# A change to a kernel

A Trainium2 kernel in raw Bass. Each change is traced through the code before it is run; then its result is given, and at the end why.

## The inputs

From the reference program:

~~~python
kernel_name = 'mk_gnn_resnorm_d4_gnn_r8_17ee26'
~~~

The reference program's inputs, by name, type and shape:

~~~text
x: float32 [6250, 64]
src: int32 [200000]
dst: int32 [200000]
edge_attr_32: float32 [200000, 32]
edge_attr_4: float32 [200000, 4]
edge_type_33: int32 [200000]
edge_type_64: int32 [200000]
L0_gnn_w1: float32 [32, 32]
L0_gnn_b1: float32 [32]
L0_gnn_w2: float32 [32, 1024]
L0_gnn_b2: float32 [1024]
L1_gnn_weight: float32 [8, 64, 64]
L1_gnn_w_comp: float32 [64, 8]
L1_gnn_loop_weight: float32 [64, 64]
L1_gnn_bias: float32 [64]
L2_gnn_weight: float32 [64, 64]
L2_gnn_bias: float32 [64]
L3_gnn_relation_emb: float32 [32, 64]
~~~

## The kernel

This version passes the check below. Parts that the changes do not touch are left out, as marked.

~~~python
from contextlib import ExitStack
import concourse.bass as bass
from concourse import mybir
ALU = mybir.AluOpType
ACT = mybir.ActivationFunctionType
F32 = mybir.dt.float32
I32 = mybir.dt.int32
U32 = mybir.dt.uint32
BF16 = mybir.dt.bfloat16
AX = mybir.AxisListType.X
P = 128
N, D, E = 6250, 64, 200000
# ... lines 13 to 15 left out
EP = 125
ET = E // EP
GS = 2 * P
BG = 8
BT = 2 * BG
NG = -(-(E + NC * (GS - 1)) // GS)
NB = -(-NG // BG)
NB += NB % 2
NG = NB * BG
NT = NG * 2
SLOTS = NG * GS
MUL, HID, SH, NBAS, NREL1 = 16, 32, 4, 8, 64
NREL3 = 32
RA = 48
R_SH, R_SRC, R_LANE, R_COEF = 32, 36, 37, 40
# ... lines 31 to 36 left out
CBITS = (NC - 1).bit_length()
PACK = 24 // CBITS
SEED = 2
class Chain:
    def __init__(self, eng, sem):
        self.eng, self.sem, self.n = eng, sem, 0
    def step(self, ins):
        self.n += 1
        ins.then_inc(self.sem, 1)
    def sync(self):
        self.eng.wait_ge(self.sem, self.n)
    def do(self, ins):
        self.step(ins)
        self.sync()
    def restart(self):
        self.eng.sem_clear(self.sem)
        self.n = 0
def hold(eng, turn, sem, val):
    eng.wait_ge(sem, val)
    eng.sem_inc(turn, 1)
def alloc(nc, ctx):
    def sb(name, shape, dt=F32):
        return ctx.enter_context(nc.sbuf_tensor(name, shape, dt))
    def ps(name, shape, dt=F32):
        return ctx.enter_context(nc.psum_tensor(name, shape, dt))
    def sem(name):
        return ctx.enter_context(nc.semaphore(name))
    return sb, ps, sem
def rank_phase(nc, g, x, src, dst, rec_a, rec_b):
    with ExitStack() as ctx:
        sb, ps, sem = alloc(nc, ctx)
# ... lines 68 to 73 left out
        acc = sb("acc", [EP, ET])
# ... lines 75 to 92 left out
        chain_s = sem("rank_chain")
# ... lines 94 to 99 left out
        block = ctx.enter_context(nc.Block())
        @block.gpsimd
        def _(pool):
            imprecise = dict(allow_small_or_imprecise_dtypes=True)
            pool.iota(g["row"][:, :], [[1, P]], base=0, channel_multiplier=0, **imprecise).then_inc(iota_done, 1)
            pool.iota(g["lane"][:, :], [[1, 1]], base=0, channel_multiplier=1, **imprecise).then_inc(iota_done, 1)
            pool.iota(gidx[:, :], [[1, NG]], base=0, channel_multiplier=0, **imprecise).then_inc(iota_done, 1)
            f = fill[:, :].rearrange("p (n r) -> p n r", r=RA)
            pool.memset(f[:, :, 0:R_LANE], 0.0).then_inc(fill_done, 1)
            pool.memset(f[:, :, R_LANE:R_LANE + 1], -1.0).then_inc(fill_done, 1)
            pool.memset(f[:, :, R_LANE + 1:RA], 0.0).then_inc(fill_done, 1)
            f = fill_b[:, :].rearrange("p (n r) -> p n r", r=RB)
            pool.memset(f[:, :, 0:1], -1.0).then_inc(fill_done, 1)
            pool.memset(f[:, :, 1:RB], 0.0).then_inc(fill_done, 1)
        @block.sync
        def _(sp):
# ... lines 116 to 123 left out
            ra = rec_a.rearrange("(p m n) r -> p m (n r)", p=P, n=13)
            rb = rec_b.rearrange("(p m n) r -> p m (n r)", p=P, n=13 * 8)
            m_a, m_b = per, per // 8
            with sp.Fori(0, m_a) as m:
                sp.dma_start(ra[:, bass.ds(m, 1), :], fill[:, :]).then_inc(filled, 16)
            with sp.Fori(0, m_b) as m:
                sp.dma_start(rb[:, bass.ds(m, 1), :], fill_b[:, :]).then_inc(filled, 16)
# ... lines 131 to 168 left out
                    ch.do(dve.tensor_scalar(mask[:, :], high[:, :], g["row"][0:EP, bass.ds(c, 1)], 0.0, ALU.is_equal, ALU.add,
                                            accum_out=count[:, bass.ds(c, 1)]))
# ... lines 171 to 193 left out
                ch.do(dve.scalar_tensor_tensor(out=g["map"][k][:, :], in0=four[:, :, 1], scalar=float(2 ** CBITS),
                                               in1=four[:, :, 0], op0=ALU.mult, op1=ALU.add))
                ch.restart()
                with dve.Fori(0, NC) as c:
                    ch.do(dve.tensor_scalar(mask[:, :], high[:, :], g["row"][0:EP, bass.ds(c, 1)], None, ALU.is_equal))
# ... lines 199 to 202 left out
def scatter_phase(nc, g, ea_t, ea4, type64, type33, w1, b1, w_comp, rec_a, rec_b):
    with ExitStack() as ctx:
        sb, ps, sem = alloc(nc, ctx)
        C = 16
        NBLK = ET // C
        W = C * EP
# ... lines 209 to 224 left out
        p_coef = [ps(f"p_coef{q}", [P, 512]) for q in range(2)]
# ... lines 226 to 231 left out
        chain_s = sem("s_chain")
        typed = sem("typed")
        hots = sem("hots")
# ... lines 235 to 237 left out
        turn = sem("s_turn")
        block = ctx.enter_context(nc.Block())
        @block.sync
        def _(sp):
# ... lines 242 to 245 left out
            with sp.Fori(0, NBLK // 2) as it:
                for q in range(2):
                    b = it * 2 + q
                    sp.wait_ge(edges_done, b + 1)
                    sp.dma_start(eat[q][0:HID, :], ea_t[:, bass.ds(b * W, W)]).then_inc(in_loaded[q], 16)
                    sp.dma_start(t64[q][:, :], type64[:, bass.ds(b * W, W)].broadcast_to([NREL1, W])).then_inc(in_loaded[q], 16)
                    sp.wait_ge(sent[q], it * (32 * C) + 16)
                    sp.dma_start(rec[q][:, :, R_SH:R_SH + SH], ea4[:, bass.ds(b * C, C), :]).then_inc(sh_loaded[q], 16)
# ... lines 254 to 271 left out
        def _(pe):
# ... lines 273 to 276 left out
            pe.sem_inc(edges_done, SEED)
            pe.sem_inc(deg_done, 1)
            with pe.Fori(0, NBLK // 2) as it:
                for q in range(2):
# ... lines 281 to 286 left out
                    for j in range(C):
                        ins = pe.matmul(p_coef[q][0:EP, j * NBAS:(j + 1) * NBAS], oht[q][:, j * EP:(j + 1) * EP], wcs[:, :],
                                        start=True, stop=True)
                    ins.then_inc(edges_done, 1)
                    hold(pe, turn, hots, b + 1)
                    for k in range(2):
                        for j in range(C):
                            ins = pe.matmul(p_deg[k][:, 0:NC], ohl[:, k, j, :], ohh[:, k, j, :], start=False,
                                            stop=False, skip_group_check=True)
                    ins.then_inc(deg_done, 1)
        @block.scalar
        def _(act):
            act.sem_inc(acted, 2 * SEED)
            with act.Fori(0, NBLK // 2) as it:
                for q in range(2):
                    b = it * 2 + q
                    hold(act, turn, edges_done, b + 1 + SEED)
                    hold(act, turn, sent[q], it * (32 * C) + 16)
                    act.activation(rec[q][:, :, 0:HID], p_hid[q][0:EP, :, :], ACT.Silu).then_inc(acted, 1)
                    act.activation(rec[q][:, :, R_COEF:RA], p_coef[q][0:EP, 0:C * NBAS].rearrange("p (c b) -> p c b", b=NBAS),
                                   ACT.Copy).then_inc(acted, 1)
        @block.vector
        def _(dve):
# ... lines 310 to 321 left out
            lane3 = g["row"][0:EP, :].unsqueeze(1).broadcast_to([EP, C, P])
            chunk3 = g["row"][0:EP, 0:NC].unsqueeze(1).broadcast_to([EP, C, NC])
            with dve.Fori(0, NBLK // 2) as it:
                for q in range(2):
# ... lines 326 to 347 left out
                    dve.sem_inc(hots, 1)
# ... lines 349 to 353 left out
def shared(g, names):
    for n in names:
        if n not in g["sems"]:
            g["sems"][n] = g["top"].enter_context(g["nc"].semaphore(n))
# ... lines 358 to 361 left out
        def _(sp):
            for s in sems:
                sp.sem_clear(s)
def bc(ap, shape):
    return ap.broadcast_to(shape)
def store_nodes(sp, table, src, width, done):
    full = (NC - 1) * P
    sp.dma_start(table[0:full, 0:width].rearrange("(c p) d -> p c d", p=P), src[:, 0:NC - 1, 0:width]).then_inc(done, 16)
    rest = min(table.shape[0] - full, P)
    sp.dma_start(table[full:full + rest, 0:width], src[0:rest, NC - 1, 0:width]).then_inc(done, 16)
def norm_phase(nc, g, upd, scale, table, tag, bias=None, relu=False):
    with ExitStack() as ctx:
        sb, ps, sem = alloc(nc, ctx)
        y = sb("y" + tag, [P, NC, D])
        stat = sb("stat" + tag, [P, 4, NC])
        stored = sem("stored" + tag) if table is not None else None
        both = shared(g, ("n_chain", "var_done", "root_done", "x_done"))
        chain_s, var_done, root_done, x_done = both
        ctx.callback(clear_shared, nc, both)
        block = ctx.enter_context(nc.Block())
# ... lines 382 to 404 left out
        def _(act):
            act.wait_ge(var_done, 1)
            act.activation(stat[:, 3, :], stat[:, 2, :], ACT.Sqrt).then_inc(root_done, 1)
        if table is not None:
            @block.sync
            def _(sp):
                sp.wait_ge(x_done, 1)
                store_nodes(sp, table, g["x"], D, stored)
                sp.wait_ge(stored, 32)
def times_phase(nc, g, src, weight, width, dst, tag, w=None):
    with ExitStack() as ctx:
        sb, ps, sem = alloc(nc, ctx)
        K = 7
# ... lines 418 to 423 left out
        both = shared(g, ("staged", "turn_done", "copied", "out_done", "kept", "t_turn"))
        staged, turn_done, copied, out_done, kept, turn = both
        ctx.callback(clear_shared, nc, both)
        block = ctx.enter_context(nc.Block())
        @block.sync
        def _(sp):
            if weight is not None:
                sp.dma_start(w[:, :], weight).then_inc(loaded, 16)
            else:
                sp.sem_inc(loaded, 16)
            sp.wait_ge(loaded, 16)
        @block.vector
        def _(dve):
            dve.sem_inc(kept, 1)
            with dve.Fori(0, NC // K) as i:
                hold(dve, turn, kept, i + 1)
                dve.tensor_copy(stage[:, :, :], src[:, bass.ds(i * K, K), 0:D]).then_inc(staged, 1)
                hold(dve, turn, out_done, i + 1)
                dve.tensor_copy(dst[:, bass.ds(i * K, K), 0:width],
                                p_out[:, 0:K * width].rearrange("p (k d) -> p k d", d=width)).then_inc(kept, 1)
        @block.tensor
        def _(pe):
            pe.wait_ge(loaded, 16)
            with pe.Fori(0, NC // K) as i:
                hold(pe, turn, staged, i + 1)
                for k in range(K):
                    ins = pe.transpose(p_turn[:, k, :], stage[:, k, :], g["ident"][:, :])
                ins.then_inc(turn_done, 1)
                hold(pe, turn, copied, i + 1)
                for k in range(K):
                    ins = pe.matmul(p_out[:, k * width:(k + 1) * width], turned[:, k, :], w[:, :], start=True, stop=True)
                ins.then_inc(out_done, 1)
        @block.scalar
        def _(act):
            with act.Fori(0, NC // K) as i:
                hold(act, turn, turn_done, i + 1)
                act.activation(turned[:, 0:K, :], p_turn[:, 0:K, :], ACT.Copy).then_inc(copied, 1)
def all_blocks(eng, blocks, body):
    with eng.Fori(0, blocks // 2 - 1) as it:
        for q in range(2):
            body(it * 2 + q, q, it, 2)
    for q in range(2):
        body(blocks - 2 + q, q, blocks // 2 - 1, 1 - q)
def chunks(eng, gmap, word):
    v = eng.value_load(gmap[0:1, bass.ds(word, 1)], min_val=0, max_val=2 ** (CBITS * PACK) - 1)
    regs = [eng.to_reg((v >> (CBITS * f)) & (2 ** CBITS - 1)) for f in range(PACK)]
    return [eng.bass.s_assert_within(eng.snap(r), 0, NC - 1,
                                     skip_runtime_bounds_check_because="the map's entries are made with a minimum with NC - 1")
            for r in regs]
def add_groups(dve, ch, chunk, acc, part):
    for k, c in enumerate(chunk):
        at = acc[:, bass.ds(c, 1), :]
        ch.do(dve.tensor_tensor(at, at, part(k), ALU.add))
def product_phase(nc, g, x, w2, b2, rec_a, acc):
    with ExitStack() as ctx:
        sb, ps, sem = alloc(nc, ctx)
# ... lines 480 to 488 left out
        idx = [sb(f"l0_idx{q}", [P, BT], U32) for q in range(2)]
        hot = [sb(f"l0_hot{q}", [P, BT, P]) for q in range(2)]
        xg = [sb(f"l0_xg{q}", [P, BT, D]) for q in range(2)]
# ... lines 492 to 499 left out
        p_sum = ps("l0_sum", [P, BG, D])
        loaded, rec_in = sem("l0_loaded"), [sem(f"rec_in{q}") for q in range(2)]
        gathered = [sem(f"l0_gathered{q}") for q in range(2)]
        turned, kept, rad_done, tile_done, msg_done, sum_done, rec_used, w_done, turn, chain_s, pc, feat_done, split_done, w_split, w_stacked, added = (
            sem("l0_" + n) for n in ("turned", "kept", "rad_done", "tile_done", "msg_done", "sum_done",
                                     "rec_used", "w_done", "turn", "chain", "pool_chain", "feat_done", "split_done", "w_split", "w_stacked", "added"))
        block = ctx.enter_context(nc.Block())
        ra = rec_a.rearrange("(n p k) r -> p n (k r)", p=P, k=2)
        @block.sync
        def _(sp):
# ... lines 510 to 515 left out
            with sp.Fori(0, NB // 2) as it:
                for q in range(2):
                    b = it * 2 + q
                    sp.wait_ge(rec_used, b + 1)
                    sp.dma_start(rec[q][:, :, :].rearrange("p (n k) r -> p n (k r)", k=2),
                                 ra[:, bass.ds(b * BG, BG), :]).then_inc(rec_in[q], 16)
        @block.gpsimd
        def _(pool):
# ... lines 524 to 529 left out
            with pool.Fori(0, NB // 2) as it:
                for q in range(2):
# ... lines 532 to 545 left out
                    ch.step(pool.tensor_copy(g["src_a"][:, bass.ds(b * BT, BT)], rec[q][:, :, R_SRC]))
                    ch.step(pool.tensor_copy(g["lane_a"][:, bass.ds(b * BT, BT)], rec[q][:, :, R_LANE]))
                    ch.sync()
                    for j in range(BT):
                        pool.indirect_dma_start(xg[q][:, j, :], None, x[:, :],
                                                bass.IndirectOffsetOnAxis(ap=idx[q][:, j:j + 1], axis=0)).then_inc(gathered[q], 16)
# ... lines 552 to 568 left out
        def _(act):
            act.sem_inc(kept, SEED)
            with act.Fori(0, NB) as b:
                for k in range(BT // 4):
                    hold(act, turn, turned, b * (BT // 4) + k + 1)
                    hold(act, turn, rad_done, b * BT + 4 * k + 1)
                    act.activation(hid_t[k % 2][:, :, :, :], p_turn[:, :, :, :], ACT.Copy).then_inc(kept, 1)
        @block.tensor
        def _(pe):
            pe.wait_ge(w_done, 1)
            pe.wait_ge(w_stacked, 6 * 16)
            pe.sem_inc(added, 1)
            pe.sem_inc(rad_done, 5)
            Q = BT // 4
            def turn_quad(b, q, k):
                hold(pe, turn, kept, b * Q + (k + SEED))
                for j in range(4):
                    for i in range(2):
                        ins = pe.transpose(p_turn[:, j, i, :], h_stack[q][:, 4 * k + j, i, :, :].rearrange("p a c -> p (a c)"),
                                           ident_b[:, :])
                ins.then_inc(turned, 1)
            def tile(b, j):
                hold(pe, turn, tile_done, b * BT + (j + 1))
                for i in range(2):
                    for h in range(2):
                        ins = pe.matmul(p_rad[j % 2][:, h * 512:(h + 1) * 512], hid_t[j // 4 % 2][:, j % 4, i, :],
                                        w_stack[i][:, h * 512:(h + 1) * 512], start=(i == 0), stop=(i == 1))
                ins.then_inc(rad_done, 1)
# ... lines 597 to 603 left out
            def body(b, q, it, left):
                for j in range(2, BT):
                    if j % 4 == 0:
                        hold(pe, turn, kept, b * Q + (j // 4 + 1 + SEED))
# ... lines 608 to 610 left out
                if left:
                    first_tiles(b + 1, 1 - q, it + q)
                hold(pe, turn, msg_done, b + 1)
                hold(pe, turn, added, b + 1)
                for j in range(BT):
                    ins = pe.matmul(p_sum[:, j // 2, :], hot[q][:, j, :], msg[:, j, :], start=(j % 2 == 0), stop=(j % 2 == 1))
                ins.then_inc(sum_done, 1)
            first_tiles(0, 0, 0)
            all_blocks(pe, NB, body)
        @block.vector
        def _(dve):
            ch = Chain(dve, chain_s)
            alpha = (2.0 * MUL) ** -0.5
            ch.step(dve.tensor_copy(ident_b[:, :], g["ident"][:, :]))
            ch.step(dve.memset(acc[:, :, :], 0.0))
            dve.wait_ge(loaded, 32)
            ch.step(dve.tensor_scalar(w2s[:, 0:MUL * MUL], w2s[:, 0:MUL * MUL], alpha, None, ALU.mult))
            ch.step(dve.tensor_scalar(w2s[:, MUL * MUL:COLS], w2s[:, MUL * MUL:COLS], alpha * 3.0 ** -0.5, None, ALU.mult))
# ... lines 629 to 634 left out
            ch.restart()
            dve.sem_inc(w_done, 1)
            lane3 = bc(g["row"][:, :].unsqueeze(1), [P, BT, P])
            dve.sem_inc(tile_done, SEED)
            dve.sem_inc(rec_used, SEED)
            def hots(q, trip):
                dve.wait_ge(rec_in[q], trip * 16 + 16)
                ch.step(dve.tensor_tensor(hot[q][:, :, :], lane3, bc(rec[q][:, :, R_LANE:R_LANE + 1], [P, BT, P]), ALU.is_equal))
            def products(b, q, j):
# ... lines 644 to 646 left out
                ch.step(dve.tensor_tensor(o[:, 0:48, :].rearrange("p (a w) u -> p a w u", a=3), w[:, 0:3],
                                          bc(f[:, j, 0:3, :].unsqueeze(2), [P, 3, MUL, MUL]), ALU.mult))
                ch.step(dve.tensor_tensor(o[:, 48:96, :].rearrange("p (w i) u -> p w i u", i=3),
                                          bc(w[:, 3].unsqueeze(2), [P, MUL, 3, MUL]),
                                          bc(f[:, j, 3:6, :].unsqueeze(1), [P, MUL, 3, MUL]), ALU.mult))
            def reduce(j, behind):
                dve.wait_ge(chain_s, ch.n - behind)
                ch.step(dve.tensor_reduce(red[:, j, :], prod[j % 3][:, :, :], AX, ALU.add))
            EARLY = BG + 2
            def first_tiles(b, q, add=lambda k: None):
# ... lines 657 to 659 left out
                dve.wait_ge(chain_s, ch.n - 2)
                dve.sem_inc(tile_done, 1)
                reduce(0, 2)
                dve.wait_ge(chain_s, ch.n - 1)
                dve.sem_inc(tile_done, 1)
                for j in range(2, EARLY):
                    products(b, q, j)
                    reduce(j - 1, 2)
                    dve.wait_ge(chain_s, ch.n - 1)
                    dve.sem_inc(tile_done, 1)
                    add(j - 2)
            def body(b, q, it, left):
                for j in range(EARLY, BT):
                    products(b, q, j)
                    reduce(j - 1, 2)
                    dve.wait_ge(chain_s, ch.n - 1)
                    dve.sem_inc(tile_done, 1)
                reduce(BT - 1, 0)
                chunk = [c for w in range(BG // PACK) for c in chunks(dve, g["map"][0], b * (BG // PACK) + w)]
                ch.sync()
                sh1 = rec[q][:, :, R_SH + 1:R_SH + SH]
                m1 = msg[:, :, MUL:D].rearrange("p t (w i) -> p t w i", i=3)
                ch.step(dve.tensor_tensor(msg[:, :, 0:MUL], red[:, :, 0:MUL], red[:, :, MUL:2 * MUL], ALU.add))
                ch.do(dve.tensor_tensor(m1, bc(red[:, :, 32:48].unsqueeze(3), [P, BT, MUL, 3]),
                                        bc(sh1.unsqueeze(2), [P, BT, MUL, 3]), ALU.mult))
                dve.sem_inc(rec_used, 1)
                ch.do(dve.tensor_tensor(msg[:, :, MUL:D], msg[:, :, MUL:D], red[:, :, 48:96], ALU.add))
                dve.sem_inc(msg_done, 1)
                if left:
                    hots(1 - q, it + q)
                def add(k):
                    if k == 0:
                        dve.wait_ge(sum_done, b + 1)
                    at = acc[:, bass.ds(chunk[k], 1), :]
                    ch.step(dve.tensor_tensor(at, at, p_sum[:, k:k + 1, :], ALU.add))
                if left:
                    first_tiles(b + 1, 1 - q, add)
                else:
                    for k in range(BG):
                        add(k)
                        ch.sync()
                ch.sync()
                dve.sem_inc(added, 1)
                ch.restart()
            hots(0, 0)
            first_tiles(0, 0)
            ch.sync()
            ch.restart()
# ... lines 708 to 749 stand in the diff
            with pe.Fori(0, NB // 2) as it:
                for q in range(2):
                    b = it * 2 + q
                    hold(pe, turn, hot_done, b + 1)
                    for k in range(BG):
                        hold(pe, turn, outer_done, b * BG + (k + 1))
                        hold(pe, turn, added, b * BG + (k + 1))
                        for j in range(2):
                            ins = pe.matmul(p_sum[k % 4][:, :], hot[q][:, 2 * k + j, :],
                                            outer[k % 3][:, j, :, :].rearrange("p b d -> p (b d)"), start=(j == 0), stop=(j == 1))
                        ins.then_inc(sum_done, 1)
# ... lines 761 to 787 stand in the diff
                        dve.wait_ge(chain_s, ch.n - 1)
                        add(k - 2)
                        dve.wait_ge(chain_s, ch.n - 1)
                    else:
                        ch.sync()
                    dve.sem_inc(outer_done, 1)
# ... lines 794 to 802 stand in the diff
                ch.sync()
                dve.sem_inc(added, 3)
# ... lines 805 to 811 stand in the diff
        K = NBAS * D // P
        w = sb("basis_w", [P, K, D])
        stage = sb("b_stage", [P, K, P])
        turned = sb("b_turned", [P, K, P])
        p_turn = ps("b_turn", [P, K, P])
        p_out = ps("b_out", [P, D])
        loaded, staged, turn_done, copied, out_done, kept, turn = (sem("b_" + n) for n in (
            "loaded", "staged", "turn_done", "copied", "out_done", "kept", "turn"))
        block = ctx.enter_context(nc.Block())
        @block.sync
        def _(sp):
            sp.dma_start(w[:, :, :], wt.rearrange("(k p) d -> p k d", p=P)).then_inc(loaded, 16)
            sp.wait_ge(loaded, 16)
        @block.vector
        def _(dve):
            dve.sem_inc(kept, 1)
            with dve.Fori(0, NC) as i:
                hold(dve, turn, kept, i + 1)
                dve.tensor_copy(stage[:, :, :].rearrange("p k d -> p (k d)").unsqueeze(1), z[:, bass.ds(i, 1), :]).then_inc(staged, 1)
                hold(dve, turn, out_done, i + 1)
                at = acc[:, bass.ds(i, 1), :]
                dve.tensor_tensor(at, at, p_out[:, :].unsqueeze(1), ALU.add).then_inc(kept, 1)
        @block.tensor
        def _(pe):
            pe.wait_ge(loaded, 16)
            with pe.Fori(0, NC) as i:
                hold(pe, turn, staged, i + 1)
                for k in range(K):
                    ins = pe.transpose(p_turn[:, k, :], stage[:, k, :], g["ident"][:, :])
                ins.then_inc(turn_done, 1)
                hold(pe, turn, copied, i + 1)
                for k in range(K):
                    ins = pe.matmul(p_out[:, :], turned[:, k, :], w[:, k, :], start=(k == 0), stop=(k == K - 1))
                ins.then_inc(out_done, 1)
        @block.scalar
        def _(act):
            with act.Fori(0, NC) as i:
                hold(act, turn, turn_done, i + 1)
                act.activation(turned[:, :, :], p_turn[:, :, :], ACT.Copy).then_inc(copied, 1)
def bias_phase(nc, g, bias, row, tag):
    with ExitStack() as ctx:
        _, _, sem = alloc(nc, ctx)
        done = sem("bias_in" + tag)
        block = ctx.enter_context(nc.Block())
        @block.sync
        def _(sp):
            sp.dma_start(row[:, :], bias.broadcast_to([P, D])).then_inc(done, 16)
            sp.wait_ge(done, 16)
# ... lines 860 to 917 stand in the diff
        chain_s, rooted, degreed, h_done, stored = (sem("sc_" + n) for n in ("chain", "rooted", "degreed", "h_done", "stored"))
        block = ctx.enter_context(nc.Block())
        @block.vector
        def _(dve):
            ch = Chain(dve, chain_s)
            ch.do(dve.tensor_scalar(g["stat"][:, :], g["deg"][1][:, :], 1.0, None, ALU.add))
            dve.sem_inc(degreed, 1)
            dve.wait_ge(rooted, 1)
            ch.do(dve.reciprocal(g["dis"][:, :], g["stat"][:, :]))
            ch.do(dve.tensor_tensor(h[:, :, :], h[:, :, :], bc(g["dis"][:, :].unsqueeze(2), [P, NC, D]), ALU.mult))
            dve.sem_inc(h_done, 1)
        @block.scalar
        def _(act):
            act.wait_ge(degreed, 1)
            act.activation(g["stat"][:, :], g["stat"][:, :], ACT.Sqrt).then_inc(rooted, 1)
        @block.sync
        def _(sp):
            sp.wait_ge(h_done, 1)
            store_nodes(sp, table, h, D, stored)
            sp.wait_ge(stored, 32)
def in_norm_phase(nc, g):
    with ExitStack() as ctx:
        _, _, sem = alloc(nc, ctx)
        chain_s = sem("in_chain")
        block = ctx.enter_context(nc.Block())
        @block.vector
        def _(dve):
            ch = Chain(dve, chain_s)
            ch.do(dve.tensor_scalar(g["stat"][:, :], g["deg"][0][:, :], 1.0, None, ALU.add))
            ch.do(dve.reciprocal(g["stat"][:, :], g["stat"][:, :]))
def add_phase(nc, acc, h, tag):
    with ExitStack() as ctx:
        _, _, sem = alloc(nc, ctx)
        done = sem("add_done" + tag)
        block = ctx.enter_context(nc.Block())
        @block.vector
        def _(dve):
            dve.tensor_tensor(acc[:, :, :], acc[:, :, :], h[:, :, :], ALU.add).then_inc(done, 1)
            dve.wait_ge(done, 1)
def load_src_order(nc, g, rec_b, rel_emb, rel_tab, rel_t):
    with ExitStack() as ctx:
        sb, ps, sem = alloc(nc, ctx)
        rec = sb("b_rec", [P, NG, 2, RB])
        sq = sb("rel_sq", [NREL3, D])
        p_rel = ps("p_rel", [D, NREL3])
        rec_in, rel_in, chain_s, squared, rooted, turned = (sem("ld_" + n) for n in (
            "rec_in", "rel_in", "chain", "squared", "rooted", "turned"))
        block = ctx.enter_context(nc.Block())
        @block.sync
        def _(sp):
            sp.dma_start(rel_tab[:, 0:D], rel_emb).then_inc(rel_in, 16)
            sp.dma_start(rec[:, :, :, :].rearrange("p n k r -> p n (k r)"),
                         rec_b.rearrange("(n p k) r -> p n (k r)", p=P, k=2)).then_inc(rec_in, 16)
        @block.tensor
        def _(pe):
            pe.wait_ge(rel_in, 16)
            pe.transpose(p_rel[:, :], rel_tab[:, 0:D], g["ident"][0:NREL3, 0:NREL3]).then_inc(turned, 1)
        @block.scalar
        def _(act):
            act.wait_ge(squared, 1)
            act.activation(rel_tab[:, D + 1:D + 2], sq[:, 0:1], ACT.Sqrt).then_inc(rooted, 1)
        @block.vector
        def _(dve):
            ch = Chain(dve, chain_s)
            dve.wait_ge(rel_in, 16)
            ch.do(dve.tensor_tensor(sq[:, :], rel_tab[:, 0:D], rel_tab[:, 0:D], ALU.mult))
# ... lines 984 to 995 left out
def point_phase(nc, g, tab, table, tag):
    with ExitStack() as ctx:
        sb, ps, sem = alloc(nc, ctx)
# ... lines 999 to 1001 left out
        both = shared(g, ("pt_chain", "pt_squared", "pt_rooted", "pt_warped", "pt_done"))
        chain_s, squared, rooted, warped, done = both
        ctx.callback(clear_shared, nc, both)
        block = ctx.enter_context(nc.Block())
        @block.vector
        def _(dve):
            ch = Chain(dve, chain_s)
            ch.step(dve.memset(tab[:, :, T_USED:TW], 0.0))
            ch.do(dve.tensor_tensor(sq[:, :, :], tab[:, :, 0:D], tab[:, :, 0:D], ALU.mult))
# ... lines 1011 to 1020 left out
            ch.do(dve.tensor_scalar(t[:, 0, :], t[:, 0, :], -4.0, 4.0, ALU.mult, ALU.add))
            ch.do(dve.tensor_tensor(t[:, 2, :], t[:, 0, :], t[:, 5, :], ALU.mult))
            ch.step(dve.tensor_tensor(tab[:, :, T_ALPHA], t[:, 4, :], t[:, 3, :], ALU.mult))
            ch.step(dve.tensor_tensor(tab[:, :, T_P2], t[:, 4, :], t[:, 4, :], ALU.mult))
# ... lines 1025 to 1031 left out
        def _(act):
            act.wait_ge(squared, 1)
            act.activation(t[:, 2, :], t[:, 1, :], ACT.Sqrt).then_inc(rooted, 1)
            act.wait_ge(rooted, 1)
            act.activation(t[:, 4, :], t[:, 2, :], ACT.Tanh).then_inc(warped, 1)
            act.activation(t[:, 5, :], t[:, 2, :], ACT.Exp, scale=-2.0).then_inc(warped, 1)
        @block.sync
        def _(sp):
            sp.wait_ge(done, 1)
            store_nodes(sp, table, tab, TW, stored)
            sp.wait_ge(stored, 32)
def hop_phase(nc, g, tab, rel_tab, table, acc, tag):
    with ExitStack() as ctx:
        sb, ps, sem = alloc(nc, ctx)
        W, Q = 2 * BT, BT // 2
        NW = NT // W
        idx = [sb(f"h_idx{q}" + tag, [P, W], U32) for q in range(2)]
        hot = [sb(f"h_hot{q}" + tag, [P, W, P]) for q in range(2)]
# ... lines 1050 to 1062 left out
        p_sum = ps("h_sum" + tag, [P, 2 * BG, D])
        gathered = [sem(f"h_gathered{q}" + tag) for q in range(2)]
        both = shared(g, ["h_" + n for n in ("hot_done", "turned", "kept", "picked", "taken", "sum_done", "tails_used", "turn",
                                             "chain", "pool_chain", "asked", "told", "relu_done", "copied", "added")])
# ... lines 1067 to 1069 left out
        block = ctx.enter_context(nc.Block())
        @block.gpsimd
        def _(pool):
            ch = Chain(pool, pc)
            with pool.Fori(0, NW // 2) as it:
                for q in range(2):
                    b = it * 2 + q
                    hold(pool, turn, tails_used, b + 1)
                    ch.do(pool.tensor_copy(idx[q][:, :], g["dst_b"][:, bass.ds(b * W, W)]))
                    for j in range(W):
                        pool.indirect_dma_start(tg[q][:, j, :], None, table[:, :],
                                                bass.IndirectOffsetOnAxis(ap=idx[q][:, j:j + 1], axis=0)).then_inc(gathered[q], 16)
                    ch.restart()
        @block.tensor
        def _(pe):
            def turn_quad(b, q, k):
# ... lines 1086 to 1089 left out
                for j in range(4):
                    ins = pe.transpose(p_rturn[:, j, :], rhot[q][:, 4 * k + j, :], g["ident_b"][:, :])
                ins.then_inc(turned, 1)
            def pick(b, q):
                hold(pe, turn, hot_done, b * 2 + 1)
                turn_quad(b, q, 0)
                for k in range(Q):
# ... lines 1097 to 1102 left out
                    if k % 2 == 0:
                        chunk = chunks(pe, g["map"][1], b * (2 * BG // PACK) + k // 2)
# ... lines 1105 to 1108 left out
                    for j in range(4):
                        ins = pe.matmul(p_rel[:, j, 0:D + 2], rhot_t[k % 2][:, j, :], rel_tab[:, :], start=True, stop=True)
                    ins.then_inc(picked, 1)
            def body(b, q, it, left):
                if left:
                    pick(b + 1, 1 - q)
                hold(pe, turn, added, b + 1)
                for j in range(W):
                    if j % BT == 0:
                        hold(pe, turn, relu_done, b * 2 + (j // BT + 1))
                    ins = pe.matmul(p_sum[:, j // 2, :], hot[q][:, j, :], v1[:, j, :], start=(j % 2 == 0), stop=(j % 2 == 1))
                    if j % BT == BT - 1:
                        ins.then_inc(sum_done, 1)
# ... lines 1122 to 1126 left out
        def _(act):
            def keep(b, k):
                hold(act, turn, turned, b * Q + (k + 1))
                act.activation(hot_t[k % 2][:, :, :], p_turn[k % 2][:, :, :], ACT.Copy).then_inc(copied, 1)
                act.activation(rhot_t[k % 2][:, :, :], p_rturn[:, :, :], ACT.Copy).then_inc(copied, 1)
# ... lines 1132 to 1134 left out
            def quad(b, q, k):
# ... lines 1136 to 1138 left out
                act.activation(hg[q][:, 4 * k:4 * k + 4, :], p_head[k % 2][:, :, 0:T_USED], ACT.Copy).then_inc(copied, 1)
                act.activation(rg[q][:, 4 * k:4 * k + 4, :], p_rel[:, :, 0:D + 2], ACT.Copy).then_inc(copied, 1)
# ... lines 1141 to 1143 left out
            def body(b, q, it, left):
# ... lines 1145 to 1167 left out
            act.sem_inc(kept, SEED)
# ... lines 1169 to 1174 left out
        def _(dve):
# ... lines 1176 to 1178 left out
            dve.sem_inc(tails_used, SEED)
            dve.sem_inc(added, 1)
            lane3 = bc(g["row"][:, :].unsqueeze(1), [P, BT, P])
# ... lines 1182 to 1184 left out
            def hots(q, b, half):
                z, cols = slice(half * BT, half * BT + BT), bass.ds(b * W + half * BT, BT)
                ch.step(tt(hot[q][:, z, :], lane3, bc(g["lane_b"][:, cols].unsqueeze(2), [P, BT, P]), ALU.is_equal))
                ch.step(tt(rhot[q][:, z, :], rel3, bc(g["rel_b"][:, cols].unsqueeze(2), [P, BT, NREL3]), ALU.is_equal))
                ch.sync()
                dve.sem_inc(hot_done, 1)
# ... lines 1191 to 1194 left out
            def tails(q, it):
                dve.wait_ge(gathered[q], it * (16 * W) + 16 * W)
# ... lines 1197 to 1214 left out
            def body(b, q, it, left):
                h, t, r = hg[q], tg[q], rg[q]
                def op(f):
                    for half in range(2):
# ... lines 1219 to 1227 left out
                        if ch.n > 1:
                            dve.wait_ge(chain_s, ch.n - 1)
# ... lines 1230 to 1348 left out
                chunk = []
# ... lines 1350 to 1356 left out
                for half in range(2):
                    dve.wait_ge(sum_done, b * 2 + (half + 1))
# ... lines 1359 to 1363 left out
                dve.sem_inc(added, 1)
# ... lines 1365 to 1371 left out
def unit_phase(nc, g, acc, ent, tab, tag):
    with ExitStack() as ctx:
        sb, ps, sem = alloc(nc, ctx)
        sq = sb("u_sq" + tag, [P, NC, D])
        t = sb("u_t" + tag, [P, 3, NC])
        both = shared(g, ("u_chain", "u_squared", "u_rooted"))
        chain_s, squared, rooted = both
        ctx.callback(clear_shared, nc, both)
        block = ctx.enter_context(nc.Block())
# ... lines 1381 to 1395 left out
        def _(act):
            act.wait_ge(squared, 1)
            act.activation(t[:, 1, :], t[:, 0, :], ACT.Sqrt).then_inc(rooted, 1)
def copy_phase(nc, pairs, tag):
    with ExitStack() as ctx:
        _, _, sem = alloc(nc, ctx)
        done = sem("copy_done" + tag)
        block = ctx.enter_context(nc.Block())
        @block.vector
        def _(dve):
            for a, b in pairs:
                dve.tensor_copy(a, b).then_inc(done, 1)
            dve.wait_ge(done, len(pairs))
def run(nc, x, src, dst, ea_t, ea4, type33, type64, w1, b1, w2, b2, wt, w_comp, loop_w, bias1, w_l2, bias2, rel_emb, out):
# ... lines 1410 to 1414 left out
    with ExitStack() as top:
        sb, _, _ = alloc(nc, top)
        g = {"nc": nc, "top": top, "sems": {}, "x": sb("x_nodes", [P, NC, D]), "row": sb("row", [P, P]), "lane": sb("lane", [P, 1]),
             "ident": sb("ident", [P, P]), "inv_out": sb("inv_out", [P, NC]), "map": [None, sb("map1", [1, NG // PACK], I32)]}
        acc = sb("acc_nodes", [P, NC, D])
# ... lines 1420 to 1500 left out
~~~

## The check

Each version is built for the chip and then run in the instruction-level simulator with its race detector on. The run must end, and the outputs must be finite and agree with the reference within bounds. A version can fail by a data race, a semaphore race, a deadlock, NaN or inf, wrong values, a read of memory that it has not written, or a refusal by the build. The simulator fills memory that was never written with NaN and refuses most reads of bytes that still belong to an earlier tile.

## Change 1, to the kernel above

~~~diff
--- before.py
+++ after.py
@@ -708,42 +708,57 @@
             all_blocks(dve, NB, body)
             ch.do(dve.tensor_scalar(g["inv_out"][:, :], g["deg"][1][:, :], 1.0, None, ALU.max))
             ch.do(dve.reciprocal(g["inv_out"][:, :], g["inv_out"][:, :]))
+def quad_blocks(eng, blocks, body):
+    with eng.Fori(0, blocks // 4 - 1) as it:
+        for u in range(4):
+            body(it * 4 + u, u, it, 2)
+    for u in range(4):
+        body(blocks - 4 + u, u, blocks // 4 - 1, 1 if u < 3 else 0)
 def relation_phase(nc, g, table, rec_a, z):
     with ExitStack() as ctx:
         sb, ps, sem = alloc(nc, ctx)
-        idx = [sb(f"l1_idx{q}", [P, BT], U32) for q in range(2)]
-        coef = [sb(f"coef{q}", [P, BT, NBAS]) for q in range(2)]
+        idx = [sb(f"l1_idx{u}", [P, BT], U32) for u in range(4)]
+        coef = [sb(f"coef{u}", [P, BT, NBAS]) for u in range(4)]
         hot = [sb(f"l1_hot{q}", [P, BT, P]) for q in range(2)]
-        xg = [sb(f"l1_xg{q}", [P, BT, D]) for q in range(2)]
+        xg = [sb(f"l1_xg{u}", [P, BT, D]) for u in range(4)]
         outer = [sb(f"outer{k}", [P, 2, NBAS, D]) for k in range(3)]
         p_sum = [ps(f"l1_sum{k}", [P, NBAS * D]) for k in range(4)]
-        coef_in = [sem(f"coef_in{q}") for q in range(2)]
-        gathered = [sem(f"l1_gathered{q}") for q in range(2)]
-        hot_done, outer_done, sum_done, block_done, turn, chain_s, pc, added = (
-            sem("l1_" + n) for n in ("hot_done", "outer_done", "sum_done", "block_done", "turn", "chain", "pool_chain", "added"))
+        p_coef = ps("l1_pcoef", [P, 2, BT, NBAS])
+        p_row = ps("l1_row", [P, 512])
+        coef_in = [sem(f"coef_in{u}") for u in range(4)]
+        gathered = [sem(f"l1_gathered{u}") for u in range(4)]
+        row_ready, coef_ready, coef_used, idx_ready, hot_done, outer_done, sum_done, turn, chain_s, added = (
+            sem("l1_" + n) for n in ("row_ready", "coef_ready", "coef_used", "idx_ready", "hot_done", "outer_done", "sum_done",
+                                     "turn", "chain", "added"))
         block = ctx.enter_context(nc.Block())
         ra = rec_a.rearrange("(n p k) r -> p n k r", p=P, k=2)
         @block.sync
         def _(sp):
-            with sp.Fori(0, NB // 2) as it:
-                for q in range(2):
-                    b = it * 2 + q
-                    sp.wait_ge(block_done, b + 1)
+            sp.sem_inc(coef_ready, 4)
+            with sp.Fori(0, NB // 4) as it:
+                for u in range(4):
+                    b = it * 4 + u
+                    sp.wait_ge(coef_ready, b + 1)
                     for k in range(2):
-                        sp.dma_start(coef[q][:, :, :].rearrange("p (n k) r -> p n k r", k=2)[:, :, k, :],
-                                     ra[:, bass.ds(b * BG, BG), k, R_COEF:RA]).then_inc(coef_in[q], 16)
+                        sp.dma_start(coef[u][:, :, :].rearrange("p (n k) r -> p n k r", k=2)[:, :, k, :],
+                                     ra[:, bass.ds(b * BG, BG), k, R_COEF:RA]).then_inc(coef_in[u], 16)
+        @block.scalar
+        def _(act):
+            act.activation(p_row[:, 0:P], g["row"][:, :], ACT.Copy).then_inc(row_ready, 1)
+            with act.Fori(0, NB // 4) as it:
+                for u in range(4):
+                    b = it * 4 + u
+                    hold(act, turn, coef_in[u], it * 32 + 32)
+                    hold(act, turn, coef_used, b + 1)
+                    act.activation(p_coef[:, u % 2, :, :], coef[u][:, :, :], ACT.Copy).then_inc(coef_ready, 1)
         @block.gpsimd
         def _(pool):
-            ch = Chain(pool, pc)
-            with pool.Fori(0, NB // 2) as it:
-                for q in range(2):
-                    b = it * 2 + q
-                    hold(pool, turn, block_done, b + 1)
-                    ch.do(pool.tensor_copy(idx[q][:, :], g["src_a"][:, bass.ds(b * BT, BT)]))
-                    ch.restart()
+            with pool.Fori(0, NB // 4) as it:
+                for u in range(4):
+                    hold(pool, turn, idx_ready, it * 4 + (u + 1))
                     for j in range(BT):
-                        pool.indirect_dma_start(xg[q][:, j, :], None, table[:, :],
-                                                bass.IndirectOffsetOnAxis(ap=idx[q][:, j:j + 1], axis=0)).then_inc(gathered[q], 16)
+                        pool.indirect_dma_start(xg[u][:, j, :], None, table[:, :],
+                                                bass.IndirectOffsetOnAxis(ap=idx[u][:, j:j + 1], axis=0)).then_inc(gathered[u], 16)
         @block.tensor
         def _(pe):
             pe.sem_inc(sum_done, SEED)
@@ -761,27 +776,30 @@
         @block.vector
         def _(dve):
             ch = Chain(dve, chain_s)
+            for u in range(4):
+                dve.tensor_copy(idx[u][:, :], g["src_a"][:, u * BT:(u + 1) * BT]).then_inc(idx_ready, 1)
             ch.do(dve.memset(z[:, :, :], 0.0))
             ch.restart()
-            dve.sem_inc(block_done, SEED)
+            dve.sem_inc(coef_used, SEED)
             dve.sem_inc(added, 4)
-            lane3 = bc(g["row"][:, :].unsqueeze(1), [P, BT, P])
+            dve.wait_ge(row_ready, 1)
+            lane3 = bc(p_row[:, 0:P].unsqueeze(1), [P, BT, P])
             def hots(q, b):
                 ch.do(dve.tensor_tensor(hot[q][:, :, :], lane3, bc(g["lane_a"][:, bass.ds(b * BT, BT)].unsqueeze(2), [P, BT, P]),
                                         ALU.is_equal))
                 dve.sem_inc(hot_done, 1)
-            def body(b, q, it, left):
+            def body(b, u, it, left):
                 chunk = []
                 def add(k):
                     dve.wait_ge(sum_done, b * BG + (k + 1 + SEED))
                     at = z[:, bass.ds(chunk[k], 1), :]
                     ch.step(dve.tensor_tensor(at, at, p_sum[k % 4][:, :].unsqueeze(1), ALU.add))
-                dve.wait_ge(gathered[q], it * (16 * BT) + 16 * BT)
-                dve.wait_ge(coef_in[q], it * 32 + 32)
+                dve.wait_ge(gathered[u], it * (16 * BT) + 16 * BT)
+                dve.wait_ge(coef_ready, b + 5)
                 for k in range(BG):
                     two = slice(2 * k, 2 * k + 2)
-                    ch.step(dve.tensor_tensor(outer[k % 3][:, :, :, :], bc(coef[q][:, two, :].unsqueeze(3), [P, 2, NBAS, D]),
-                                              bc(xg[q][:, two, :].unsqueeze(2), [P, 2, NBAS, D]), ALU.mult))
+                    ch.step(dve.tensor_tensor(outer[k % 3][:, :, :, :], bc(p_coef[:, u % 2, two, :].unsqueeze(3), [P, 2, NBAS, D]),
+                                              bc(xg[u][:, two, :].unsqueeze(2), [P, 2, NBAS, D]), ALU.mult))
                     if k % PACK == 0:
                         chunk.extend(chunks(dve, g["map"][0], b * (BG // PACK) + k // PACK))
                     if k >= 2:
@@ -794,9 +812,11 @@
                     if k >= 3:
                         dve.sem_inc(added, 1)
                 ch.sync()
-                dve.sem_inc(block_done, 1)
+                dve.sem_inc(coef_used, 1)
+                if left == 2:
+                    dve.tensor_copy(idx[u][:, :], g["src_a"][:, bass.ds((b + 4) * BT, BT)]).then_inc(idx_ready, 1)
                 if left:
-                    hots(1 - q, b + 1)
+                    hots((u + 1) % 2, b + 1)
                 for k in (BG - 2, BG - 1):
                     ch.sync()
                     add(k)
@@ -805,7 +825,7 @@
                 ch.restart()
             hots(0, 0)
             ch.restart()
-            all_blocks(dve, NB, body)
+            quad_blocks(dve, NB, body)
 def basis_phase(nc, g, z, wt, acc):
     with ExitStack() as ctx:
         sb, ps, sem = alloc(nc, ctx)
@@ -860,58 +880,65 @@
 def spread_phase(nc, g, table, acc):
     with ExitStack() as ctx:
         sb, ps, sem = alloc(nc, ctx)
-        idx = [sb(f"l2_idx{q}", [P, BT], U32) for q in range(2)]
+        idx = [sb(f"l2_idx{u}", [P, BT], U32) for u in range(4)]
         hot = [sb(f"l2_hot{q}", [P, BT, P]) for q in range(2)]
-        xg = [sb(f"l2_xg{q}", [P, BT, D]) for q in range(2)]
+        xg = [sb(f"l2_xg{u}", [P, BT, D]) for u in range(4)]
         p_sum = [ps(f"l2_sum{q}", [P, BG, D]) for q in range(2)]
-        gathered = [sem(f"l2_gathered{q}") for q in range(2)]
-        hot_done, sum_done, added, turn, chain_s, pc = (
-            sem("l2_" + n) for n in ("hot_done", "sum_done", "added", "turn", "chain", "pool_chain"))
-        block = ctx.enter_context(nc.Block())
+        p_row = ps("l2_row", [P, 512])
+        gathered = [sem(f"l2_gathered{u}") for u in range(4)]
+        row_ready, idx_ready, hot_done, sum_done, added, turn, chain_s = (
+            sem("l2_" + n) for n in ("row_ready", "idx_ready", "hot_done", "sum_done", "added", "turn", "chain"))
+        block = ctx.enter_context(nc.Block())
+        @block.scalar
+        def _(act):
+            act.activation(p_row[:, 0:P], g["row"][:, :], ACT.Copy).then_inc(row_ready, 1)
         @block.gpsimd
         def _(pool):
-            ch = Chain(pool, pc)
-            with pool.Fori(0, NB // 2) as it:
-                for q in range(2):
-                    b = it * 2 + q
-                    hold(pool, turn, sum_done, b + 1)
-                    ch.do(pool.tensor_copy(idx[q][:, :], g["src_a"][:, bass.ds(b * BT, BT)]))
-                    ch.restart()
+            with pool.Fori(0, NB // 4) as it:
+                for u in range(4):
+                    hold(pool, turn, idx_ready, it * 4 + (u + 1))
                     for j in range(BT):
-                        pool.indirect_dma_start(xg[q][:, j, :], None, table[:, :],
-                                                bass.IndirectOffsetOnAxis(ap=idx[q][:, j:j + 1], axis=0)).then_inc(gathered[q], 16)
+                        pool.indirect_dma_start(xg[u][:, j, :], None, table[:, :],
+                                                bass.IndirectOffsetOnAxis(ap=idx[u][:, j:j + 1], axis=0)).then_inc(gathered[u], 16)
         @block.tensor
         def _(pe):
-            pe.sem_inc(sum_done, SEED)
-            with pe.Fori(0, NB // 2) as it:
-                for q in range(2):
-                    b = it * 2 + q
+            with pe.Fori(0, NB // 4) as it:
+                for u in range(4):
+                    b = it * 4 + u
                     hold(pe, turn, hot_done, b + 1)
-                    hold(pe, turn, gathered[q], it * (16 * BT) + 16 * BT)
+                    hold(pe, turn, gathered[u], it * (16 * BT) + 16 * BT)
                     hold(pe, turn, added, b + 1)
                     for j in range(BT):
-                        ins = pe.matmul(p_sum[q][:, j // 2, :], hot[q][:, j, :], xg[q][:, j, :], start=(j % 2 == 0),
+                        ins = pe.matmul(p_sum[u % 2][:, j // 2, :], hot[u % 2][:, j, :], xg[u][:, j, :], start=(j % 2 == 0),
                                         stop=(j % 2 == 1))
                     ins.then_inc(sum_done, 1)
         @block.vector
         def _(dve):
             ch = Chain(dve, chain_s)
+            for u in range(4):
+                dve.tensor_copy(idx[u][:, :], g["src_a"][:, u * BT:(u + 1) * BT]).then_inc(idx_ready, 1)
             ch.do(dve.memset(acc[:, :, :], 0.0))
             ch.restart()
             dve.sem_inc(added, SEED)
-            lane3 = bc(g["row"][:, :].unsqueeze(1), [P, BT, P])
-            with dve.Fori(0, NB // 2) as it:
-                for q in range(2):
-                    b = it * 2 + q
-                    dve.wait_ge(sum_done, b + 1)
-                    ch.do(dve.tensor_tensor(hot[q][:, :, :], lane3,
-                                            bc(g["lane_a"][:, bass.ds(b * BT, BT)].unsqueeze(2), [P, BT, P]), ALU.is_equal))
-                    dve.sem_inc(hot_done, 1)
-                    chunk = [c for w in range(BG // PACK) for c in chunks(dve, g["map"][0], b * (BG // PACK) + w)]
-                    dve.wait_ge(sum_done, b + 1 + SEED)
-                    add_groups(dve, ch, chunk, acc, lambda k: p_sum[q][:, k:k + 1, :])
-                    ch.restart()
-                    dve.sem_inc(added, 1)
+            dve.wait_ge(row_ready, 1)
+            lane3 = bc(p_row[:, 0:P].unsqueeze(1), [P, BT, P])
+            def hots(q, b):
+                ch.do(dve.tensor_tensor(hot[q][:, :, :], lane3,
+                                        bc(g["lane_a"][:, bass.ds(b * BT, BT)].unsqueeze(2), [P, BT, P]), ALU.is_equal))
+                dve.sem_inc(hot_done, 1)
+            def body(b, u, it, left):
+                if left:
+                    hots((u + 1) % 2, b + 1)
+                chunk = [c for w in range(BG // PACK) for c in chunks(dve, g["map"][0], b * (BG // PACK) + w)]
+                dve.wait_ge(sum_done, b + 1)
+                if left == 2:
+                    dve.tensor_copy(idx[u][:, :], g["src_a"][:, bass.ds((b + 4) * BT, BT)]).then_inc(idx_ready, 1)
+                add_groups(dve, ch, chunk, acc, lambda k: p_sum[u % 2][:, k:k + 1, :])
+                ch.restart()
+                dve.sem_inc(added, 1)
+            hots(0, 0)
+            ch.restart()
+            quad_blocks(dve, NB, body)
 def scale_phase(nc, g, h, table):
     with ExitStack() as ctx:
         _, _, sem = alloc(nc, ctx)
~~~

### Trace

1. Hunks in order.
- `quad_blocks` is new: a loop over b in fours, then a tail of four with `left` 1, 1, 1, 0.
- `relation_phase` storage: `idx`, `coef` and `xg` go from 2 to 4 slots. New PSUM tensors are `p_coef` [P,2,16,8] and `p_row` [P,512]. New semaphores are `row_ready`, `coef_ready`, `coef_used` and `idx_ready`; `block_done` and the pool chain go.
- Relation sync, scalar and gpsimd: sync is paced by `coef_ready`, a scalar block copies row and coefficients to PSUM, and gpsimd only issues gathers.
- Relation vector: it makes the idx copies and reads `p_row` and `p_coef`.
- `spread_phase`: the same four slots, `p_row`, hots one block ahead, and no seed on `sum_done`.

2. Loop counts. `NC` is 49, since 6250/128 rounds up to 49. NG = ceil((200000 + 49·255)/256) = ceil(212495/256) = 831, NB = 104, already even. 104/4 = 26, so `Fori(0, NB // 4)` covers b = 0..103. `quad_blocks` loops it = 0..24 (b = 0..99), and the tail gives b = 100..103 with it = 25. PE keeps 52 trips of two in the relation phase, and b % 2 equals u % 2. Coverage is exact.

3. Relation gathers. DVE makes four idx copies, so `idx_ready` is 4, and pool waits for `it * 4 + (u + 1)`: 1..4 at first. Block 0 with left == 2 writes idx[0] for block 4 and raises it to 5. Block 99 writes for 103, reaching 104, and pool's last wait is 25·4+4 = 104. Can this copy overwrite offsets still in use? DVE has already waited for `gathered[u]` at `it * (16 * BT) + 16 * BT`, 256 per trip, so all 16 gathers have landed in full. Can gather b+4 overwrite `xg[u]` while it is read? The idx copy follows `ch.sync()` after all outer products, so the reads are complete. DVE's queue is FIFO. Closed.

4. Relation coefficients, semaphore values. Sync seeds `coef_ready` with 4 and issues b = 0..3. ACT for b waits for `coef_in[u]` at `it * 32 + 32` and for `coef_used` >= b+1, with seed 2. Its increment takes `coef_ready` to b+5, exactly what DVE waits for. Sync for b = 4 waits for 5, meaning that fill 0 has finished reading coef[0]. At b = 103 DVE waits for 108 = 4 + 104. Can ACT's increments stand in for the seed? ACT needs a DMA that sync issues after its `sem_inc`, so no. There is no deadlock here and no semaphore race.

5. Operand rules. The outer product has one PSUM input (`p_coef`) and one SBUF input (`xg`). hots has `p_row` in PSUM and `lane_a` in SBUF. The Trainium skill's PSUM page allows a VectorE instruction one tensor input from PSUM; both fit. ACT writes fp32, a 4-byte dtype. `p_row` columns 0..127 are written before `row_ready`, and DVE waits for 1. Legal.

6. PSUM placement. `p_sum` is 4 × 512 fp32, four banks. `p_coef` is 2·16·8 = 256 fp32 = 1024 bytes per partition, half of a 2 KiB bank. `p_row` is 2048 bytes. The total is 11 KiB of 16, or 12 KiB if padded to banks, so it fits. Placed in order after four whole banks, both halves of `p_coef`, 512 bytes each, lie in one bank. Whether `p_row` begins in that same bank depends on an allocator rule not printed.

7. Can ACT write one half of `p_coef` while DVE reads the other? ACT's fill for b needs `coef_used` >= b+1. With `dve.sem_inc(coef_used, SEED)` = 2, b = 0 and b = 1 need no finished block. Fill 0 raises `coef_ready` to 5. DVE block 0 then passes `dve.wait_ge(coef_ready, b + 5)` and, once gathered, reads `p_coef[:, 0, two, :]` for k = 0..7. Meanwhile ACT needs only coef_in[1] >= 32 and coef_used >= 2, both free of DVE block 0, to write `p_coef[:, 1, :, :]`. Bytes are disjoint: 0..511 against 512..1023. The bank and all four quadrants are the same.

8. Does any other wait separate them? DVE for block 0 waits for 5, not 6, so fill 1 need not be done. ACT for block 1 does not wait for DVE's reads. A middle trip, b = 50: fill 51 needs coef_used >= 52, which is 2 + 50 finished blocks, so blocks 0..49 are done. DVE block 50 waits for coef_ready >= 55, which is fill 50. Fill 51 and the reads of block 50 have no edge between them. At the end, fill 103 against block 102 is the same. `turn` is only a count behind ACT's, PE's and pool's holds and orders nothing here.

9. How hardware treats this. The PSUM page of the Trainium skill says that ScalarE and VectorE on one bank × quadrant at once raise `PSUM_COLLISION` even at disjoint columns, and that guarding must be by bank × quadrant, not by address. The double buffer guards by address only. `p_sum[k % 4]`, by contrast, is one bank per slot, so PE writes and DVE reads of different slots stay apart.

10. Would timing hide it? A fill is 128 elements per partition and short, and in steady state it may finish while DVE runs the 2048-element hots. That is no ordering. If `p_row` shares the bank, hots itself is a colliding read. At the start a late gather may also delay DVE past fill 1, so actual overlap depends on the schedule, while the missing edge is certain.

11. Same-half reuse. Fill b+2 waits for `coef_used` b+3, incremented after block b's `ch.sync()`. Reads are complete, so the byte-level hazard closes.

12. hot slots in relation. hots for b+1 writes hot[(b+1)%2], last used by PE for block b-1, whose sums DVE waited for in `add(7)`. Closed.

13. Spread. PE for b waits for `added` >= b+1 with seed 2, so block b-2 has been drained from p_sum[u % 2]; each slot is a whole bank. DVE waits for `sum_done` b+1 with no seed, and PE no longer adds one. hots b+1 is written after DVE has seen sum_done = b, so hot of block b-1 is free. The idx copy comes after sum_done b+1, and PE had waited for the full gather, so idx[u] and xg[u] are free. `p_row` is written once before `row_ready`. Closed.

14. SBUF in relation grows by two xg slots (8 KiB), two coef slots (1 KiB) and 128 bytes. Printed tensors: z 98 KiB (49·512·4), x and acc 24.5, hot 16, xg 16, outer 12, coef 2, src_a and lane_a about 13: near 182 KiB of about 208. Other residents are left out, so no full total forms.

15. Weighing. Counts, indices, values and slot reuse all close. The remaining fault is that ACT's fill of block b+1 and DVE's reads of block b share one PSUM bank with no order between them, from block 0 on. Values would be right by bytes, so a pass depends on the detector not seeing an overlap in that bank. The forecast is a data race in the form of a PSUM bank conflict on `p_coef`.

Verdict before the run: it fails with a data race (chance of passing: 30 in 100).

### Result

The version failed with a data race.

~~~text
PsumBankConflict: PSUM bank conflict (core 0): DVE READ(l1_pcoef) and the earlier Activation WRITE(l1_pcoef) both use PSUM bank 4, partitions 0-31, and nothing orders them: the earlier instruction is Activation instruction #620 and engine DVE is only synchronized with Activation instructions through #619.
Prior Instruction I-3342 : ACT Activation out=[dt.float32@l1_pcoef_set+128:[[256, 128], [1, 128]]] in=[dt.float32@coef1_set:[[128, 128], [1, 128]], 0, 1, 0] func=ActivationFunctionType.Copy  update:S[l1_coef_ready]++1
Current Instruction I-3761 : DVE TensorTensor wait:S[l1_coef_ready]>=R[DVE_tmp_3758] out=[dt.float32@outer0_set:[[1024, 128], [1, 1024]]] in=[dt.float32@l1_pcoef_set:[[256, 128], [1, 16], [0, 64]], dt.float32@l1_xg0_set:[[1024, 128], [64, 2], [0, 8], [1, 64]]] op=AluOpType.mult  update:S[l1_chain]++1
~~~

## Trying a fix

Steps 7 to 9 found it: Activation #620 is fill 1 at `l1_pcoef_set+128`, the DVE read is block 0's at offset 0, both in bank 4; `coef_ready` covers only #619. A whole bank per slot keeps the fill-ahead, which a stricter wait would end.

~~~diff
--- before.py
+++ after.py
@@ -724,5 +724,5 @@
         outer = [sb(f"outer{k}", [P, 2, NBAS, D]) for k in range(3)]
         p_sum = [ps(f"l1_sum{k}", [P, NBAS * D]) for k in range(4)]
-        p_coef = ps("l1_pcoef", [P, 2, BT, NBAS])
+        p_coef = [ps(f"l1_pcoef{q}", [P, 4, BT, NBAS]) for q in range(2)]
         p_row = ps("l1_row", [P, 512])
         coef_in = [sem(f"coef_in{u}") for u in range(4)]
@@ -751,5 +751,5 @@
                     hold(act, turn, coef_in[u], it * 32 + 32)
                     hold(act, turn, coef_used, b + 1)
-                    act.activation(p_coef[:, u % 2, :, :], coef[u][:, :, :], ACT.Copy).then_inc(coef_ready, 1)
+                    act.activation(p_coef[u % 2][:, 0, :, :], coef[u][:, :, :], ACT.Copy).then_inc(coef_ready, 1)
         @block.gpsimd
         def _(pool):
@@ -799,5 +799,5 @@
                 for k in range(BG):
                     two = slice(2 * k, 2 * k + 2)
-                    ch.step(dve.tensor_tensor(outer[k % 3][:, :, :, :], bc(p_coef[:, u % 2, two, :].unsqueeze(3), [P, 2, NBAS, D]),
+                    ch.step(dve.tensor_tensor(outer[k % 3][:, :, :, :], bc(p_coef[u % 2][:, 0, two, :].unsqueeze(3), [P, 2, NBAS, D]),
                                               bc(xg[u][:, two, :].unsqueeze(2), [P, 2, NBAS, D]), ALU.mult))
                     if k % PACK == 0:
~~~

Each `p_coef` slot holds 4·16·8 = 512 fp32, one 2 KiB bank, so fill b+1 and the reads of block b use different banks. A slot's refill still waits for `coef_used`. Four `p_sum` banks, two for `p_coef` and one for `p_row` make seven of eight, and `p_row` stays off the coefficient banks. SBUF is unchanged. The remaining risk is a fault later in `relation_phase` or in `spread_phase`, which the first stop hid; the waits read there appear closed. Chance of passing: 88 in 100.

The patched version passed the check.

The run confirms that a bank per slot removes the conflict and that nothing it hid fails the check; the patched version was not run on a chip. It cures the fault, keeps the overlap, and costs PSUM. "fill 1" against "block 0's" is likely: the message prints no trip. "a stricter wait would end" holds for a `coef_used` seed of 1; a DVE wait for b + 6, capped at the last block, would keep fill-ahead, losing only overlap.

## Why change 1 failed

The rule that decides the case, from the PSUM page of the Trainium skill, is that two engines must be kept apart per bank × quadrant, not per byte. On a chip the harm comes when the accesses overlap: the page gives `PSUM_COLLISION` and wrong read data even at disjoint columns. Before the change DVE read the coefficients from SBUF, where this bank rule does not apply.

The trace in hindsight. Steps 6 to 9 decided it: one bank, seed 2, a wait for b + 5, and guarding per bank.

Step 15 is false where it says that a pass "depends on the detector not seeing an overlap in that bank". The message judges by order: "nothing orders them". Step 10 had already noted that the missing edge was certain.

The recounted sums hold: NB 104, 4 + 104 = 108, 11 KiB of PSUM, about 182 KiB of printed SBUF tensors.

The result settles that both halves lie in one bank. The patched version keeps the four-slot counts and the spread phase as traced, and it passed.

To carry over. When a change double-buffers a PSUM tensor between two engines, compute the bank and the 32-partition quadrants of each half. If the halves share a bank and a quadrant, look for a wait that orders the fill of one half against the reads of the other, because disjoint bytes are not enough.
